# A change to a kernel

A Trainium2 kernel in raw Bass. Each change is traced through the code before it is run; then its result is given, and at the end why.

## The inputs

The reference program's inputs, by name, type and shape:

~~~text
x: float32 [3125, 256]
src: int32 [50000]
dst: int32 [50000]
edge_attr_2: float32 [50000, 2]
L0_gnn_W_forward: float32 [64, 256]
L0_gnn_W_reverse: float32 [64, 256]
L0_gnn_attn_forward: float32 [1, 4, 64]
L0_mix_Wq: float32 [4, 256, 256]
L0_mix_Wk: float32 [4, 256, 256]
L0_mix_Wv: float32 [4, 256, 256]
L0_mix_Wo: float32 [4, 256, 256]
L0_mix_bo: float32 [4, 256]
L0_mix_ln1_g: float32 [4, 256]
L0_mix_ln1_b: float32 [4, 256]
L0_mix_W1: float32 [4, 256, 1024]
L0_mix_b1: float32 [4, 1024]
L0_mix_W2: float32 [4, 1024, 256]
L0_mix_b2: float32 [4, 256]
L0_mix_ln2_g: float32 [4, 256]
L0_mix_ln2_b: float32 [4, 256]
L0_ffn_gate_w: float32 [256, 8]
L0_ffn_gate_b: float32 [8]
L0_ffn_W1: float32 [8, 256, 512]
L0_ffn_b1: float32 [8, 512]
L0_ffn_W2: float32 [8, 512, 256]
L0_ffn_b2: float32 [8, 256]
L1_gnn_weight: float32 [512, 256]
L1_gnn_bias: float32 [256]
L1_mix_w_qkv: float32 [256, 768]
L1_mix_b_qkv: float32 [768]
L1_mix_kln_g: float32 [32]
L1_mix_kln_b: float32 [32]
L1_mix_vln_g: float32 [32]
L1_mix_vln_b: float32 [32]
L1_mix_w1: float32 [256, 256]
L1_mix_b1: float32 [256]
L1_mix_w2: float32 [256, 256]
L1_mix_b2: float32 [256]
L1_ffn_Wr: float32 [256, 8]
L1_ffn_br: float32 [8]
L1_ffn_W1: float32 [8, 256, 256]
L1_ffn_b1: float32 [8, 256]
L1_ffn_g1: float32 [8, 256]
L1_ffn_be1: float32 [8, 256]
L1_ffn_m1: float32 [8, 256]
L1_ffn_v1: float32 [8, 256]
L1_ffn_W2: float32 [8, 256, 256]
L1_ffn_b2: float32 [8, 256]
L1_ffn_g2: float32 [8, 256]
L1_ffn_be2: float32 [8, 256]
L1_ffn_m2: float32 [8, 256]
L1_ffn_v2: float32 [8, 256]
L1_ffn_Wo: float32 [8, 256, 256]
L1_ffn_bo: float32 [8, 256]
~~~

## The kernel

This version passes the check below. Parts that the changes do not touch are left out, as marked.

~~~python
from contextlib import ExitStack, contextmanager
import concourse.bass as bass
from concourse import mybir
F32 = mybir.dt.float32
R32 = mybir.dt.float32r
I32 = mybir.dt.int32
ALU = mybir.AluOpType
ACT = mybir.ActivationFunctionType
AX = mybir.AxisListType
P = 128
D = 256
H = D // P
N = 3125
TP = 125
NT = N // TP
GT = 5
NG = NT // GT
# ... lines 18 to 20 left out
NCH = 400
RW = 100
RR = NCH // RW
CG = 10
NCG = NCH // CG
GC = CG // 2
PR = CG // 2
# ... lines 28 to 39 left out
    def __call__(self, instruction, by=1):
# ... lines 41 to 52 left out
def loop(engine, count, *tallies):
    start = [(t.base, t.n) for t, _ in tallies]
    with engine.Fori(0, count) as i:
# ... lines 56 to 71 left out
MW = MF + MH
# ... lines 73 to 76 left out
MSG_RING = 4
# ... lines 78 to 86 left out
X_FROM = 8
# ... lines 88 to 130 left out
def build(nc, ctx, a, out):
# ... lines 132 to 142 left out
    spill = dram("spill", (NCG, P, CG * MW))
# ... lines 144 to 209 left out
    pb = ctx.enter_context(nc.psum_tensor("pb", [P, 2, 512], F32))
# ... lines 211 to 260 left out
    xin = sb("xin", [TP, NT, D], F32, s3)
    ex = sb("ex", [P, NCH, MH], F32, s3)
    msg = sb("msg", [P, MSG_RING, CG, MW], F32, s3)
# ... lines 264 to 465 left out
        if m + 1 < 2 * NG:
            R_A[m + 1], F = F, F + 2
        R_B[m], F = F, F + 2
    def y_head(h):
        return Y_AGG + h + Y_ADDS[max(P_UNIT[b] for b in range(NPT) if P_TILE[b] <= h)]
    def y_unit(m):
        return Y_AGG + P_TILE[P_OF[m] + 1] + Y_ADDS[m]
    def d_done(m):
        return F_FFN1 + 4 + 4 * (m + 1)
    def first_tiles(m):
        return range(SUB[m % 2][1] - 1)
    def last_tile(m):
        return (SUB[m % 2][1] - 1,)
    def edge_group(n):
        return E_GROUPS[n]
    KV_GROUPS = {3 + k * 22 // (W_KV - 2): k for k in range(W_KV - 2)}
    def kv_group(n):
        return KV_GROUPS.get(n)
    def ret_bursts(m):
        first, last = [W_KV * UG + (W_RET - W_KV) * UG * i // (2 * NG) for i in (m, m + 1)]
        at = last - (last - first) // 2
        return range(first, at), range(at, last)
    def bursts(m):
        if m >= P_UNIT[NPT - 1]:
            return range(0), range(0)
        first, last = [W_RET * UG + (NGR - W_RET) * UG * i // P_UNIT[NPT - 1] for i in (m, m + 1)]
        at = first + (last - first) // 2
        return range(first, at), range(at, last)
    def chunk_landed(k):
        b = k % (UB * UG)
        return s[f"rw{b}"], (8 * NUN + 16 * len(range(b, NT, 4)) if b < 4 else past.get(f"rw{b}", 0)) + 16 * (k // (UB * UG) + 1)
    def chunk_used(k):
        n, c = divmod(k, UG)
        return (s["win_ps"], NPR + n + 1) if c == UG - 1 else (s["ch_used"], past["ch_used"] + n * (UG - 1) + c + 1)
    def groups_added(n):
        return NPR + PR + 2 * n
    C_SOFT, C_BIAS, T_BIAS = [], [], []
    for part in PARTS:
        T_BIAS.append(T_BIAS[-1] + 1 + 3 * len(PARTS[len(T_BIAS) - 1]) if T_BIAS else 0)
        C_SOFT.append((C_BIAS[-1] if C_BIAS else 0) + len(part) + 1)
        C_BIAS.append(C_SOFT[-1] + 1 + 3 * len(part))
    bias_items = [[(k, i) for k in range(len(part)) for i in range(3)] for part in PARTS]
    cw_parts = hn[:, :, :].rearrange("p t d -> p (t d)")
    unit_banks = [[pa[:, i] for i in range(3)], [pt[:, i] for i in range(2)]]
    kv_banks = [pg[:, 0], pb[:, 1]]
    ret_banks = [pg[:, 0], pt[:, 0]]
    s_banks, v_bank = [pb[:, 0], pt[:, 0]], pt[:, 1]
    tile_ring = [pa[:, 0], pa[:, 1], pa[:, 2]]
    up_ring = [pb[:, 0], pb[:, 1], pt[:, 0]]
    burst_banks = [pg[:, 0], pt[:, 1]]
    def tile_bank(m, i):
        return tile_ring[(y_unit(m) - y_unit(first_of(m)) + i) % len(tile_ring)]
    def up_bank(m, F):
        return up_ring[(F - F_A[first_of(m)]) % len(up_ring)]
    def burst_bank(n):
        return burst_banks[n % 2]
    def win_bank(n):
        return (kv_banks if n < W_KV else ret_banks)[n % 2]
    s = {}
    for n in ("stage x_ld edge_ld w_ld const pool_w dve_w dve_go act_go pe_go "
              "mvr sdr hn_ready t_ps t_hi t_lo y_ps y_used row_st "
              "settle_DVE settle_PE settle_Pool settle_SP settle_Activation gat0 gat1 msg_ready msg_st0 msg_st1 "
              "msg_ld0 msg_ld1 msg_one oh_ready wm_ready ax_ready win_ps win_used "
              "g_ps g_used out_st "
              "up_ps gf_done f_hi f_lo act_used "
              "sm_ld bo_ld b2_ready wq_ld wvo_ld w1_ld w2_ld wq_hi wq_lo bq_go bq_ps bq_ev w1_hi w1_lo b1_ps b1_ready w1b w2_hi w2_lo "
              "n_st n_rs n_ap n_T n_hi n_lo h_st h_rs h_ap h_T h_hi h_lo q_sm q_T q_hi q_lo m_ps m_add "
              "kp_ps k_ev qp_ps q_ev kmax km_T km_red km_d km_go bc_ps k_sub k_corr k_exp q_sub q_exp "
              "t_acc cs_up tn_go tn_T ta_go cx_ps cx_go mo_ps mo_hi mo_lo d_ps d_add "
              "xin_ld p6_ld lg_go ex_go cw_go e_ready "
              "t1_st0 t1_st1 t1_st2 t1_st3 t1_st4 z_ready p7_ld kv_go sq_go kv_ready pe7 dve7 g7 "
              "ra_ld ra_used ra_oh ra_mm ra_w rb_ld rb_in rb_oh rb_mm rb_w rb_sum "
              "cwt cwg_in row_go rw0 rw1 rw2 rw3 rw4 rw7 o1_ready "
              "p9_ld f_ld0 f_ld1 f_split bn_go act9").split():
        s[n] = sem(n)
    past = {}
    for new, old, value in (("e_ld0", "wq_ld", 128), ("e_ld1", "bo_ld", 128), ("e_ld2", "wvo_ld", 128), ("e_ld3", "sm_ld", 320 + 32 * NL),
                            ("row2_st0", "row_st", 32 * NG + 16), ("row2_st1", "x_ld", 32), ("x_ld1", "p7_ld", 0), ("x_ld2", "p9_ld", 0),
                            ("x_ld3", "f_ld0", 0), ("x_ld4", "f_ld1", 0), ("be6_ld", "w_ld", 48),
                            ("z_add", "tn_T", NL), ("z_ve", "cx_ps", NL), ("z_nr", "cx_go", NL), ("hot_w", "bq_ps", NL), ("b1_go", "bq_ev", NL), ("deg_used", "mo_ps", NL), ("lgt_ps", "km_red", NL * NG), ("lgt_go", "mo_hi", NL), ("us_hi", "bq_go", NL), ("us_lo", "km_go", NL * NG),
# ... lines 546 to 552 stand in the diff
                            ("cg_used", "d_add", GT * NL * NG), ("tr_hi", "q_hi", 3 * NG * NL)):
        s[new], past[new] = s[old], value
    block = ctx.enter_context(nc.Block())
    xg = a["x"].rearrange("(g t p) d -> g p t d", g=NG, p=TP)
    og = out.rearrange("(g t p) d -> g p t d", g=NG, p=TP)
    def x_loaded(g):
        return s[f"x_ld{g}"] if g else s["x_ld"]
    def by_rows(dst, src_):
        for rows in (slice(0, 112), slice(112, TP)):
            yield dst[rows], src_[rows]
    def stage_end(eng, n):
        eng.drain().then_inc(s["stage"], 1)
        eng.wait_ge(s["stage"], 5 * n)
    def settle(eng):
        eng.sem_inc(s["settle_" + eng.engine.name], 1)
    def slot_free(t, j):
        return t + (2, 0, 1, 1, 1)[j]
    def hi_lo_products(ps, lhs, rhs, first=True, last=True):
        for n, (l, r) in enumerate(((0, 0), (0, 1), (1, 0))):
            mm = nc.tensor.matmul(ps, lhs(l), rhs(r), start=first and n == 0, stop=last and n == 2)
        return mm
    class Bank:
        def __init__(self, ap):
            self.ap, self.used = ap, None
        def take(self, engine):
            if self.used:
                engine.wait_ge(*self.used)
            return self.ap
    def expert_of(values, u):
        return bass.ds(values[u], 1)
    def unit_experts(engine):
        return [v for i in range(0, NUN, 8) for v in nc.values_load_multi_w_load_instructions(
            uei[0:1, i:i + 8], engines=[engine], min_val=0, max_val=NE - 1,
            skip_runtime_bounds_check_because="stage 6 makes it with a minimum of NE - 1 from sums of comparisons")[1]]
    def hn_T(n):
        return gth[:, n % 2]
    def hot_b(g):
        return ohb[:, g % 2]
    def gate_rows(g):
        return hn2[0:TP] if g % 2 else hn
    spare_f = tmp88[:, :, :].rearrange("p a b -> p (a b)")
    tab_f = scan[:, 1].rearrange("p t e -> p (t e)")[:, 0:8 * NUN].rearrange("p (k c) -> p k c", k=4)
    idn = kk
    def yo_rows(u, i):
        return hn2[:, i, :] if u % 2 else yo[:, i, :]
    def cg_rows(t, k):
        return cg[:, t % 4 * 2 + k, :]
    y_banks = [[pa[:, 0], pa[:, 1]], [pa[:, 2], pg[:, 0]]]
    def group(l, g):
        return l * NG + g
    def zs(t, n):
        return z[:, t:t + n, :]
    def two(bank, n):
        return bank[0:TP, 0:n * D].rearrange("p (t d) -> p t d", t=n)
    def slot_start(l, g):
        return group(l, g) * 2 * FT
    def turned(bank, n):
        return bank[:, 0:n * 2 * P].rearrange("p (t h c) -> p h t c", t=n, h=H)[:, :, :, 0:TP]
    def mix_bank(l, g, p):
        return d_banks[(group(l, 0) * GT + 2) % 3] if g == 0 and p == 2 else (a_bank, b_bank, a_bank)[p]
    def bias_bank():
        return u_banks[1]
    HEAD_K, HEAD_Q = d_banks, [a_bank, b_bank, u_banks[0]]
    def spare(l, g):
        return (group(l, g) * GT + 2) % 3
    slots = [(l, g) for l in range(NL) for g in range(NG)]
    msg_first = [MSG_HEAD + sum(MSG_SLOT[b] for _, b in slots[:k]) for k in range(len(slots))]
    def rest_flag(eng):
        return eng.value_load(rest_i[0:1, 0:1], min_val=0, max_val=1)
    @block.sync
    def _(sp):
        sp.dma_start(wfr[:, 0, :], a["L0_gnn_W_forward"]).then_inc(s["w_ld"], 16)
        sp.dma_start(wfr[:, 1, :], a["L0_gnn_W_reverse"]).then_inc(s["w_ld"], 16)
        sp.dma_start(att[:, :], a["L0_gnn_attn_forward"][0]).then_inc(s["w_ld"], 16)
        row = RR * CH
        full = E // row
        part = E - full * row
        wide_ = full // 16 * 16
        srcs = src_r[:, :, :].rearrange("p r e -> p (r e)")
        dsts = dst_r[:, :, :].rearrange("p r e -> p (r e)")
        attrs = attr_r[:, :, :, :].rearrange("p r e c -> p (r e c)")
        def edge_rows(to, flat, first, n, at=0, size=row, k=1):
# ... lines 635 to 637 left out
        def pad_rows(to, flat, k=1):
# ... lines 639 to 641 left out
        def x_rows_load(g):
            for to, of in by_rows(x0[:, g * GT:(g + 1) * GT, :], xg[g]):
                sp.dma_start(to, of).then_inc(x_loaded(g), 16)
        x_rows_load(0)
        edge_rows(dsts, a["dst"], 0, wide_)
        edge_rows(srcs, a["src"], 0, wide_)
        x_rows_load(1)
        sp.wait_ge(s["const"], 1)
        edge_rows(dsts, a["dst"], wide_, full - wide_)
        edge_rows(dsts, a["dst"], full, 1, 0, part)
        edge_rows(srcs, a["src"], wide_, full - wide_)
        edge_rows(srcs, a["src"], full, 1, 0, part)
        pad_rows(srcs, a["src"])
        x_rows_load(2)
        edge_rows(attrs, flat_attr, 0, wide_, k=2)
        edge_rows(attrs, flat_attr, wide_, full - wide_, k=2)
        edge_rows(attrs, flat_attr, full, 1, 0, part, k=2)
        pad_rows(attrs, flat_attr, 2)
        for g in range(3, NG):
            x_rows_load(g)
        def layer_loads(l):
            sp.dma_start(wqkr[:, :, 0:D], a["L0_mix_Wq"][l].rearrange("(h p) n -> p h n", p=P)).then_inc(s["wq_ld"], 16)
            sp.dma_start(wqkr[:, :, D:2 * D], a["L0_mix_Wk"][l].rearrange("(h p) n -> p h n", p=P)).then_inc(s["wq_ld"], 16)
            sp.dma_start(bor[:, l % 2, :], a["L0_mix_bo"][l:l + 1]).then_inc(s["bo_ld"], 16)
            sp.dma_start(b2r[:, l % 2, :], a["L0_mix_b2"][l:l + 1].to_broadcast([2, D])).then_inc(s["bo_ld"], 16)
            sp.dma_start(wv[:, :, :], a["L0_mix_Wv"][l].rearrange("(h p) n -> p h n", p=P)).then_inc(s["wvo_ld"], 16)
            sp.dma_start(wo[:, :, :], a["L0_mix_Wo"][l].rearrange("(h p) n -> p h n", p=P)).then_inc(s["wvo_ld"], 16)
        def bias_load(l):
            sp.dma_start(w1r[:, :, :], a["L0_mix_W1"][l].rearrange("(h p) n -> p h n", p=P)).then_inc(s["w1b"], 16)
        layer_loads(0)
        for n, name in enumerate(("ln1", "ln2")):
            for to, part in ((lng, "_g"), (lnb, "_b")):
                for l in range(NL):
                    sp.dma_start(to[:, l, n, :], a["L0_mix_" + name + part][l].rearrange("(h p) -> p h", p=P),
                                 allow_slow_non_contiguous=True).then_inc(s["sm_ld"], 16)
        for l in range(NL):
            sp.dma_start(b1c[:, l, :], a["L0_mix_b1"][l].rearrange("(f p) -> p f", p=P),
                         allow_slow_non_contiguous=True).then_inc(s["sm_ld"], 16)
        bias_load(NL - 1)
        t0 = table0.rearrange("(g t p) c -> g p t c", g=NG, p=TP)
        for g in range(NG):
            sp.wait_ge(s["y_used"], g * GT + GT + 3)
            for to, of in by_rows(t0[g], trow[:, g * GT:(g + 1) * GT, :]):
                sp.dma_start(to, of).then_inc(s["row_st"], 16)
        sp.wait_ge(s["row_st"], 32 * NG + 16)
        stage_end(sp, 1)
        def up_load(l):
            sp.dma_start(w1r[:, :, :], a["L0_mix_W1"][l].rearrange("(h p) n -> p h n", p=P)).then_inc(s["w1_ld"], 16)
        def down_load(l):
            sp.dma_start(w2r[:, :, :], a["L0_mix_W2"][l].rearrange("(c p) n -> p c n", p=P)).then_inc(s["w2_ld"], 16)
        def store_message(i):
            sp.wait_ge(s["msg_ready"], i + 1)
            sp.dma_start(spill[i // 2][:, i % 2 * GC * MW:(i % 2 + 1) * GC * MW],
                         m2[:, i % 2].rearrange("p c f -> p (c f)")).then_inc(s[f"msg_st{i % 2}"], 16)
        down_load(0)
        for i in range(NL):
            l = NL - 1 - i
            sp.wait_ge(s["b1_ps"], i + 1)
            if l:
                bias_load(l - 1)
            sp.wait_ge(s["b1_ready"], i + 1)
            sp.dma_start(b1_rows[l].rearrange("(r c) -> r c", r=2), b1row[:, i % 2, :]).then_inc(s["sm_ld"], 16)
            sp.wait_ge(s["sm_ld"], 16 * 5 * NL + 32 * i + 16)
            sp.dma_start(b1t[:, l, :], b1_rows[l].rearrange("(f p) -> p f", p=P),
                         allow_slow_non_contiguous=True).then_inc(s["sm_ld"], 16)
        for k, (l, g) in enumerate(slots):
            if g == 0 and l + 1 < NL:
                sp.wait_ge(s["qp_ps"], 3 * NG * (l + 1))
                sp.wait_ge(s["kp_ps"], 3 * NG * (l + 1))
                sp.wait_ge(s["mo_ps"], l + 1)
                sp.wait_ge(s["b2_ready"], l)
                layer_loads(l + 1)
            for i in range(MSG_SLOT[g]):
                if i == 2 and g == NG - 1 and l + 1 < NL:
                    sp.wait_ge(s["up_ps"], F_LAYER * (l + 1))
                    up_load(l + 1)
                    sp.wait_ge(s["act_used"], F_LAYER * (l + 1) + 4)
                    down_load(l + 1)
                store_message(msg_first[k] + i)
        for b in range(2):
            sp.wait_ge(s[f"msg_st{b}"], 16 * NCG)
# ... lines 723 to 737 stand in the diff
                sp.wait_ge(s["ra_used"], n + 1)
                sp.dma_start(msg[:, 0].rearrange("p c f -> p (c f)"),
                             spill[bass.ds(n, 1)].rearrange("o p c -> p (o c)")).then_inc(s["ra_ld"], 16)
        stage_end(sp, 3)
        for e in range(NE):
            sp.dma_start(e2[:, e, :, :],
                         a["L0_ffn_W2"][e].rearrange("(c p) n -> p c n", p=P)).then_inc(s[f"e_ld{e // 2}"], 16)
            if e == 0:
                sp.dma_start(be6[:, :, :].rearrange("p e d -> p (e d)"),
                             a["L0_ffn_b2"].rearrange("(o e) d -> o (e d)", o=1).to_broadcast([P, NE * D])).then_inc(s["be6_ld"], 16)
                sp.dma_start(b1r[:, :, :], a["L0_ffn_b1"].rearrange("e (c p) -> p e c", p=P),
                             allow_slow_non_contiguous=True).then_inc(s["be6_ld"], 16)
            if e < NG:
                sp.wait_ge(s["hn_ready"], T_MOE + (e + 1) * GT + 1)
                for to, of in by_rows(table2.rearrange("(g t p) c -> g p t c", g=NG, p=TP)[e], gate_rows(e)[:, :, :]):
                    sp.dma_start(to, of).then_inc(s[f"row2_st{e % 2}"], 16)
        def p9(out_, in_):
            sp.dma_start(out_, in_).then_inc(s["p9_ld"], 16)
        for n in range(2):
            for k, name in enumerate(("g", "be", "m", "v", "b")):
                p9(bnraw[(n * 5 + k) * NE:(n * 5 + k + 1) * NE, :], a[f"L1_ffn_{name}{n + 1}"])
        def p7(out_, in_, slow=False):
            sp.dma_start(out_, in_, allow_slow_non_contiguous=slow).then_inc(s["p7_ld"], 16)
        sp.wait_ge(s["tab_go"], past["tab_go"] + 1)
        experts = unit_experts(mybir.EngineType.SP)
        def up_weights(u):
            if u >= 3:
                sp.wait_ge(s["us_lo"], past["us_lo"] + (u - 2) * MT)
            sp.dma_start(e1[:, u % 3, :, :], a["L0_ffn_W1"][expert_of(experts, u)].rearrange("o (h p) n -> p (o h) n", p=P)
                         ).then_inc(s[f"uw_ld{u % 3}"], 16)
        for u in range(4):
            up_weights(u)
        for u in range(NUN):
            if u + 4 < NUN:
                up_weights(u + 4)
            sp.wait_ge(s["yo_go"], past["yo_go"] + 2 * u + 2)
            if u == 0:
                p7(qw[:, :, :], a["L1_mix_w_qkv"].rearrange("(h p) n -> p h n", p=P))
                p7(bkv[:, :], a["L1_mix_b_qkv"].rearrange("(o n) -> o n", o=1).to_broadcast([TP, 3 * D]))
                for h in range(AH):
                    p7(bq[h % 4 * AD:h % 4 * AD + AD, h // 4:h // 4 + 1],
                       a["L1_mix_b_qkv"][h * 3 * AD:h * 3 * AD + AD].rearrange("(p o) -> p o", o=1), True)
                for n, part in enumerate("gb"):
                    of = a[f"L1_mix_kln_{part}"]
                    for b in range(P // AD):
                        p7(kcol[b * AD:(b + 1) * AD, n:n + 1], of.rearrange("(p o) -> p o", o=1), True)
                    p7(vrow[:, n, :], a[f"L1_mix_vln_{part}"].rearrange("(o n) -> o n", o=1).to_broadcast([P, AD]))
                p7(awr[:, :, :], a["L1_gnn_weight"][0:D].rearrange("(h p) n -> p h n", p=P))
                p7(aw[:, :, :], a["L1_gnn_weight"][D:2 * D].rearrange("(h p) n -> p h n", p=P))
                p7(mraw[:, 0:H, :], a["L1_mix_w1"].rearrange("(h p) n -> p h n", p=P))
                p7(mraw[:, H:2 * H, :], a["L1_mix_w2"].rearrange("(h p) n -> p h n", p=P))
                p7(mb1[:, :], a["L1_mix_b1"].rearrange("(h p) -> p h", p=P), True)
        p7(bs2[:, 0, :], a["L1_mix_b2"].rearrange("(o n) -> o n", o=1).to_broadcast([TP, D]))
        p7(bs2[:, 1, :], a["L1_gnn_bias"].rearrange("(o n) -> o n", o=1).to_broadcast([TP, D]))
        def token_rows(t):
            if t >= 4:
                sp.wait_ge(s["cg_used"], past["cg_used"] + t - 3)
            sp.dma_start(cg_rows(t, 0)[0:TP], ytok[t * TP:(t + 1) * TP, :]).then_inc(s[f"cg_ld{t % 4}"], 16)
        for i in range(4):
            sp.wait_ge(s[f"yo_st{i}"], past[f"yo_st{i}"] + 16 * (NUN // 2))
        for n in range(NT + TABLE_LAG):
            if n < NT:
                token_rows(n)
            t = n - TABLE_LAG
            if t < 0:
                continue
            sp.wait_ge(s["y_used"], 3 + Y_TAB + t + 1)
            for to, of in by_rows(table1[t * TP:(t + 1) * TP], trow1[:, t % GT, :, :].rearrange("p k d -> p (k d)").bitcast(F32)):
                sp.dma_start(to, of).then_inc(s[f"t1_st{t % GT}"], 16)
        p9(gwf[:, :, :], a["L1_ffn_Wr"].rearrange("(h p) e -> p h e", p=P))
        p9(lgb[:, :], a["L1_ffn_br"].rearrange("(o e) -> o e", o=1).to_broadcast([TP, NE]))
        def expert_loads(w):
            if w:
                sp.wait_ge(s["f_split"], 2 * w)
            for k, name in enumerate(("W1", "W2", "Wo")):
                sp.dma_start(fraw[:, k * H:(k + 1) * H, :],
                             a["L1_ffn_" + name][w % NE].rearrange("(h p) n -> p h n", p=P)).then_inc(s["f_ld0"], 16)
        def store_part(b):
            for g in PARTS[b]:
                sp.wait_ge(s["y_used"], 3 + y_unit(max(m for m in range(NM) if UNIT_LIST[m][1] == g)) + SUB[1][1])
                for to, of in by_rows(og[g], z[:, g * GT:(g + 1) * GT, :]):
                    sp.dma_start(to, of).then_inc(s["out_st"], 16)
# ... lines 820 to 830 left out
    def _(pool):
# ... lines 832 to 858 left out
        stage_end(pool, 1)
        def fetch(i):
            if i >= 2:
                pool.wait_ge(s["msg_ready"], i - 1)
            if i >= 1:
                pool.wait_ge(s[f"gat{(i - 1) % 2}"], 16 * GC * ((i - 1) // 2 + 1))
            for c in range(GC):
                pool.indirect_dma_start(out=gat[:, i % 2, c, :], out_offset=None, in_=table0,
                                        in_offset=bass.IndirectOffsetOnAxis(ap=srcT[:, i * GC + c:i * GC + c + 1], axis=0)
                                        ).then_inc(s[f"gat{i % 2}"], 16)
        def n_root(l, g, part):
            first, n = SUB[part]
            j = slice(first, first + n)
            pool.wait_ge(s["n_st"], 2 * group(l, g) + part + 1)
            me.link(pool, nc.gpsimd.tensor_tensor(n_rs[:, j], n_ve[:, j], mhalf[:, j], ALU.pow))
            nc.gpsimd.tensor_tensor(n_nr[:, j], n_nm[:, j], n_rs[:, j], ALU.mult).then_inc(s["n_rs"], 1)
        def h_root(l, g, part):
            first, n = SUB[part]
            j = slice(first, first + n)
            pool.wait_ge(s["h_st"], 2 * group(l, g) + part + 1)
            me.link(pool, nc.gpsimd.tensor_tensor(h_rs[:, j], h_ve[:, j], mhalf[:, j], ALU.pow))
            nc.gpsimd.tensor_tensor(h_nr[:, j], h_nm[:, j], h_rs[:, j], ALU.mult).then_inc(s["h_rs"], 1)
        me(nc.gpsimd.memset(mhalf[:, :], -0.5))
        me(nc.gpsimd.memset(quarter[:, :], 0.25))
        me(nc.gpsimd.memset(hk[:, :, :, D:KW + 1], 1.0))
        me.join(pool)
        pool.nop().then_inc(s["const"], 1)
        def fetch_next(i):
            if i + 2 < 2 * NCG:
                fetch(i + 2)
        for part in range(2):
            n_root(0, 0, part)
        fetch(0)
        fetch(1)
        for g in range(NG):
            if g + 1 < NG:
                for part in range(2):
                    n_root(0, g + 1, part)
        for l in range(NL):
            more = l + 1 < NL
            if l:
                n_root(l, NG - 1, 1)
            for part in range(2):
                h_root(l, 0, part)
            for g in range(NG):
                i = msg_first[group(l, g)]
                if more and g:
                    n_root(l + 1, g - 1, 1)
                fetch_next(i)
                if g + 1 < NG:
                    for part in range(2):
                        h_root(l, g + 1, part)
                fetch_next(i + 1)
                if more:
                    n_root(l + 1, g, 0)
                for n in range(2, MSG_SLOT[g]):
                    fetch_next(i + n)
        stage_end(pool, 2)
        def ones_column(n):
            b = n % MSG_RING
            pool.wait_ge(s[f"msg_ld{b}"], past.get(f"msg_ld{b}", 0) + 16 * (n // MSG_RING + 1))
            nc.gpsimd.memset(msg[:, b, :, MF:MF + 1], 1.0).then_inc(s["msg_one"], 1)
        nc.gpsimd.memset(acc[:, 0:2, :], 0.0).then_inc(s["const"], 1)
        ones_column(0)
        ones_column(1)
        def weigh_hots(n):
            if n == 0:
                pool.wait_ge(s["act_go"], 1 + MH)
            pool.wait_ge(s["oh_ready"], n + 1)
            for at in (slice(0, 4), slice(4, CG)):
                if n >= 2:
                    pool.wait_ge(s["win_ps"], (n - 2) * PR + at.stop // 2)
                cols = slice(n * CG + at.start, n * CG + at.stop)
                k = at.stop - at.start
                nc.gpsimd.tensor_tensor(ohx[:, n % 2, at, 0:MH - 1, :], ohd[:, n % 2, at, :].bitcast(F32).unsqueeze(2).to_broadcast([P, k, MH - 1, W]),
                                        ex[:, cols, 0:MH - 1].unsqueeze(3).to_broadcast([P, k, MH - 1, W]),
                                        ALU.mult).then_inc(s["wm_ready"], 1)
        for n in range(NCG):
            weigh_hots(n)
            if n + 2 < NCG:
# ... lines 939 to 947 stand in the diff
        me(nc.gpsimd.memset(bnh[:, :, :], -0.5))
        me(nc.gpsimd.iota(idi[:, :], pattern=[[TP, NT]], base=1, channel_multiplier=1))
        me(nc.gpsimd.iota(spare_i[:, :], pattern=[[P, 2 * NUN]], base=2 * N, channel_multiplier=1))
        me.join(pool)
        me(nc.gpsimd.affine_select(out=tri[:, :, :], in_=tri[:, :, :], compare_op=ALU.is_ge, fill=0.0,
                                   base=-1, pattern=[[1, NE], [-1, NE]], channel_multiplier=0))
        me(nc.gpsimd.affine_select(out=um[:, :], in_=um[:, :], compare_op=ALU.is_ge, fill=0.0,
                                   base=-1, pattern=[[1, TP]], channel_multiplier=-1))
        me.join(pool)
        pool.nop().then_inc(s["const"], 1)
        stage_end(pool, 3)
        for n in range(NT + 3):
            if n < NT:
                pool.wait_ge(s["g_used"], n + 1)
                nc.gpsimd.tensor_tensor(z[:, n, :], z[:, n, :], gout[:, n % 2, :], ALU.add).then_inc(s["z_add"], 1)
            if n >= 3:
                t = n - 3
                pool.wait_ge(s["z_ve"], past["z_ve"] + 2 * (t + 1))
                me.link(pool, nc.gpsimd.tensor_tensor(rs6[:, 2, t:t + 1], rs6[:, 0, t:t + 1], mhalf[:, 0:1], ALU.pow))
                me.join(pool)
                nc.gpsimd.tensor_tensor(rs6[:, 3, t:t + 1], rs6[:, 1, t:t + 1], rs6[:, 2, t:t + 1], ALU.mult).then_inc(s["z_nr"], 1)
        for b in range(2):
            pool.wait_ge(s[f"row2_st{b}"], past[f"row2_st{b}"] + 32 * len(range(b, NG, 2)))
        pool.wait_ge(s["tab_go"], past["tab_go"] + 2)
        def scatter(u):
            for i in range(2):
                pool.wait_ge(s["yo_go"], past["yo_go"] + 2 * u + i + 1)
                pool.indirect_dma_start(out=ytok, out_offset=bass.IndirectOffsetOnAxis(ap=dest[:, 2 * u + i:2 * u + i + 1], axis=0),
                                        in_=yo_rows(u, i), in_offset=None
                                        ).then_inc(s[f"yo_st{u % 2 * 2 + i}"], 16)
        for u in range(NUN):
            if u >= 2:
                pool.wait_ge(s["xg_T"], past["xg_T"] + u - 1)
            for i in range(2):
                pool.indirect_dma_start(out=xtok[:, u % 2 * 2 + i, :], out_offset=None, in_=table2,
                                        in_offset=bass.IndirectOffsetOnAxis(ap=tabi[:, 2 * u + i:2 * u + i + 1], axis=0)
                                        ).then_inc(s[f"xg_ld{u % 2}"], 16)
            if u == 4:
                pool.wait_ge(s["bn_go"], 1)
                nc.gpsimd.tensor_tensor(bnp[:, :, 3, :], bnp[:, :, 3, :], bnh[:, :, :], ALU.pow).then_inc(s["bn_go"], 1)
            if u == 3:
                pool.wait_ge(s["tab_go"], past["tab_go"] + 3)
            if u >= 3:
                scatter(u - 3)
        for u in range(NUN - 3, NUN):
            scatter(u)
        for i in range(4):
            pool.wait_ge(s[f"yo_st{i}"], past[f"yo_st{i}"] + 16 * (NUN // 2))
        for t in range(NT):
            if t >= 4:
                pool.wait_ge(s["cg_used"], past["cg_used"] + t - 3)
            pool.dma_start(cg_rows(t, 1)[0:TP], ytok[N + t * TP:N + (t + 1) * TP, :]).then_inc(s[f"cg2_ld{t % 4}"], 16)
        with pool.If(rest_flag(pool) == 1):
            for j in range(GT):
                pool.wait_ge(s[f"t1_st{j}"], 32 * NG)
            with pool.Fori(0, NU) as n:
                pool.wait_ge(s["rb_in"], n + 1)
                settle(pool)
                for c in range(UC):
                    pool.indirect_dma_start(out=x_rows[:, 0, c, :].bitcast(F32), out_offset=None, in_=table1,
                                            in_offset=bass.IndirectOffsetOnAxis(ap=idx1[:, c:c + 1], axis=0)
                                            ).then_inc(s["rb_ld"], 16)
            pool.wait_ge(s["rb_sum"], 1)
        def fetch_groups(groups):
            for k in range(groups.start * UG, groups.stop * UG):
                if k >= UB * UG:
                    pool.wait_ge(*chunk_used(k - UB * UG))
                n, c = divmod(k, UG)
                at = edge_group(n) * UG + c
                pool.indirect_dma_start(out=x_rows[:, n % UB, c, :].bitcast(F32), out_offset=None, in_=table1,
                                        in_offset=bass.IndirectOffsetOnAxis(ap=srcT[:, at:at + 1], axis=0)
                                        ).then_inc(s[f"rw{k % (UB * UG)}"], 16)
        def out_root(h):
            t = TILES[h]
            pool.wait_ge(s["sq_go"], 2 * NT + h + 1)
            nc.gpsimd.tensor_tensor(ssr[:, t:t + 1], ss[:, t:t + 1], w_half[:, :], ALU.pow).then_inc(s["row_go"], 1)
        def row_root(h):
            t = TILES[h]
            pool.wait_ge(s["mvr"], Q_FFN1 + h + 1)
            me.link(pool, nc.gpsimd.tensor_tensor(w_rs[:, t:t + 1], w_ve[:, t:t + 1], w_half[:, :], ALU.pow))
# ... lines 1028 to 1057 left out
    def _(pe):
# ... lines 1059 to 1388 left out
        for n in range(NCG):
            b = n % 2
            pe.wait_ge(s["msg_one"], n + 1)
            for q in range(PR):
                pe.wait_ge(s["wm_ready"], 2 * n + (1 if q < 2 else 2))
                pe.wait_ge(s["ax_ready"], n * PR + q + 1)
                if n:
                    pe.wait_ge(s["win_used"], (n - 1) * PR + q + 1)
                if q == 0:
                    if n >= 2:
                        pe.wait_ge(s["deg_used"], past["deg_used"] + (n - 1) * PR)
                    hots = ohd[:, b].rearrange("p (q k) w -> p q k w", k=2)
                    for k in range(2):
                        nc.tensor.matmul(pt[0:MF + 1, b, 0:PR * W].rearrange("p (q w) -> p q w", q=PR), ohd_one[:, :], hots[:, :, k, :],
                                         start=k == 0, stop=k == 1)
                for c in (2 * q, 2 * q + 1):
                    last = nc.tensor.matmul(wbank[q][0:MF + 1, 0:MH * W], msg[:, n % MSG_RING, c, 0:MF + 1],
                                            ohx[:, b, c].rearrange("p k w -> p (k w)"), start=c == 2 * q, stop=c == 2 * q + 1)
                last.then_inc(s["win_ps"], 1)
        with pe.If(rest_flag(pe) == 1):
            pe.wait_ge(s["win_used"], NPR)
            with pe.Fori(0, NCG * NW) as w:
                for c in range(CG):
                    pe.wait_ge(s["ra_oh"], w * CG + (c + 1))
                    nc.tensor.matmul(pb[0:MF + 1, 0, 0:MH * WS], msg[:, 0, c, 0:MF + 1],
                                     ohr.rearrange("p k w -> p (k w)"), start=c == 0, stop=c == CG - 1)
                    nc.tensor.matmul(pg[0:MF + 1, 0, 0:WS], msg[:, 0, c, 0:MF + 1], ohs[:, :],
# ... lines 1416 to 1424 left out
        def x_cols(g, u, k, r):
            first, n = SUB[u]
            return xT[r][:, bass.ds(g, 1) if not isinstance(g, int) else slice(g, g + 1), k,
# ... lines 1428 to 1537 left out
        with pe.If(rest_flag(pe) == 1):
            with pe.Fori(0, NU * NT) as w:
# ... lines 1540 to 1545 left out
        def chunk_sums(q, to):
# ... lines 1547 to 1553 left out
            last.then_inc(s["win_ps" if c == UG - 1 else "ch_used"], 1)
# ... lines 1555 to 1760 left out
    def _(act):
# ... lines 1762 to 1859 left out
        def w1_upper(l):
            act.wait_ge(*((s["w1_ld"], 16 * l) if l else (s["w1b"], 16 * NL)))
# ... lines 1862 to 1866 left out
        def w2_upper(l):
            act.wait_ge(s["w2_ld"], 16 * (l + 1))
# ... lines 1869 to 1968 left out
        for n in range(NCG):
            b = n % 2
            act.wait_ge(s["oh_ready"], n + 1)
            for q in range(PR):
                if n >= 2:
                    act.wait_ge(s["win_ps"], (n - 2) * PR + q + 1)
# ... lines 1975 to 2072 left out
        def unit_hidden(F, f, to, n, func, bias, scale=1.0, free=None, bank=None):
# ... lines 2074 to 2076 left out
            of = pb[:, f % 2] if bank is None else bank
            nc.scalar.activation(gf[:, f % 2, 0:n], of[:, 0:n], func, bias=bias, scale=scale).then_inc(s["gf_done"], 1)
# ... lines 2079 to 2175 left out
    def _(dve):
# ... lines 2177 to 2222 left out
        def x_stats(g):
# ... lines 2224 to 2231 left out
            of = slice(g * GT, (g + 1) * GT)
            me(nc.vector.tensor_scalar(x_nm[:, of], x_mv[:, of, 0], -1.0, None, ALU.mult))
            me.join(dve)
            nc.vector.tensor_scalar(x_ve[:, of], x_mv[:, of, 1], EPS, None, ALU.add).then_inc(s["mvr"], 1)
# ... lines 2236 to 2332 left out
        def zt(t, n=1):
            part = z[:, t:t + n, :] if isinstance(t, int) else z[:, bass.ds(t, n), :]
            return part.rearrange("p o d -> p (o d)") if n == 1 else part
        def tile_of(x, t, lo, hi):
            part = x[:, t:t + 1, lo:hi] if isinstance(t, int) else x[:, bass.ds(t, 1), lo:hi]
# ... lines 2338 to 2542 left out
        def score_max(k):
            first, last = (msg_first[group(k, 0)] if k else 0), (msg_first[group(k + 1, 0)] if k + 1 < NL else 2 * NCG)
# ... lines 2545 to 2732 left out
        def window_starts(n):
            return nc.values_load_multi_w_load_instructions(
                base_i[0:1, n * PR:(n + 1) * PR], engines=[mybir.EngineType.DVE], min_val=0, max_val=N - 1,
                skip_runtime_bounds_check_because="stage 1 clamps every window's start to 0..N - 1")[1]
        def add_windows(n, starts):
            for q, at in enumerate(starts):
                dve.wait_ge(s["win_ps"], n * PR + q + 1)
                if n * PR + q:
                    dve.wait_ge(s["win_used"], n * PR + q)
                nc.vector.tensor_tensor(acc[:, 0:MH, bass.ds(at, W)], acc[:, 0:MH, bass.ds(at, W)],
                                        wbank[q][0:MF + 1, 0:MH * W].rearrange("p (k n) -> p k n", k=MH),
                                        ALU.add).then_inc(s["win_used"], 1)
                if n * PR + q:
                    dve.wait_ge(s["deg_used"], past["deg_used"] + n * PR + q)
                degrees = acc[:, MH:MH + 1, bass.ds(at, W)].rearrange("p o n -> p (o n)")
                nc.vector.tensor_tensor(degrees, degrees, pt[0:MF + 1, n % 2, q * W:(q + 1) * W], ALU.add).then_inc(s["deg_used"], 1)
                if q == 1 and n + 2 < NCG:
                    dve.wait_ge(s["wm_ready"], 2 * (n + 1))
                    dve.wait_ge(s["ax_ready"], (n + 1) * PR)
                    one_hots(n + 2)
                if q == 1 and n + 1 < NCG:
                    following = window_starts(n + 1)
            return following if n + 1 < NCG else None
# ... lines 2756 to 2759 left out
        for n in range(NCG):
# ... lines 2761 to 2768 left out
        dve.nop().then_inc(s["win_used"], PR)
        def rest_one_hots(k, column, nodes, one_hot, free, ready):
            dve.wait_ge(free, k + 1)
            settle(dve)
            nc.vector.tensor_tensor(one_hot[:, 0:TP], nodes[:, 0:TP], restT[:, bass.ds(column, 1)].to_broadcast([P, TP]),
                                    ALU.is_equal).then_inc(ready, 1)
        with dve.If(rest_flag(dve) == 1):
            mr = Tally(s["ra_w"])
            dve.nop().then_inc(s["ra_mm"], 1)
            with loop(dve, NCG, (mr, 2 + (CG + 3) * NW)) as n:
# ... lines 2779 to 2782 left out
                mr(nc.vector.memset(msg[:, 0, :, MF:MF + 1], 1.0))
# ... lines 2784 to 2786 left out
                with loop(dve, NW, (mr, CG + 3)) as w:
                    for c in range(CG):
                        dve.wait_ge(s["ra_mm"], (n * NW + w) * CG + (c + 1))
                        settle(dve)
                        mr.link(dve, nc.vector.tensor_tensor(ohs[:, :], iow[:, :], restT[:, bass.ds(n * CG + c, 1)].to_broadcast([P, WS]),
                                                             ALU.is_equal))
                        nc.vector.tensor_tensor(ohr, ohs[:, :].unsqueeze(1).to_broadcast([P, MH, WS]),
                                                ex[:, bass.ds(n * CG + c, 1), :].rearrange("p o h -> p (o h)").unsqueeze(2).to_broadcast([P, MH, WS]),
# ... lines 2795 to 2797 left out
                    at = acc[:, 0:MH, bass.ds(w * WS, WS)]
                    mr(nc.vector.tensor_tensor(at, at, pb[0:MF + 1, 0, 0:MH * WS].rearrange("p (k n) -> p k n", k=MH), ALU.add))
                    at = acc[:, MH:MH + 1, bass.ds(w * WS, WS)].rearrange("p o n -> p (o n)")
# ... lines 2801 to 3083 left out
        def window_start(n):
            b = max(b for b in range(NPT) if E_STARTS[b] <= n)
            first, end = E_STARTS[b], E_STARTS[b + 1]
            if (n - first) % 10 == 0:
                k = min(10, end - n)
                regs = nc.values_load_multi_w_load_instructions(
                    slot_i[0:1, edge_group(n):edge_group(n) + k], engines=[mybir.EngineType.DVE], min_val=0, max_val=NT - 1,
                    skip_runtime_bounds_check_because="stage 1 makes it from a count of NT - 1 comparisons")[1]
# ... lines 3092 to 3094 left out
        def add_group(n, sums):
            at, g = window_start(n), edge_group(n)
            dve.wait_ge(s["win_ps"], NPR + n + 1)
            dve.wait_ge(s["win_used"], groups_added(n))
            for k in range(2):
                to = acc1[:, k:k + NT, :][:, bass.ds(at, 1), :].rearrange("p o d -> p (o d)")
# ... lines 3101 to 3126 left out
        with dve.If(rest_flag(dve) == 1):
            mr = Tally(s["rb_w"])
            dve.nop().then_inc(s["rb_mm"], 1)
            with loop(dve, NU, (mr, 1 + 2 * NT)) as n:
                dve.wait_ge(s["rb_mm"], n * (NT * UC) + 1)
                settle(dve)
                nc.vector.tensor_copy(idx1[:, :], srcT[:, bass.ds(n * UC, UC)]).then_inc(s["rb_in"], 1)
# ... lines 3134 to 3137 left out
                with loop(dve, NT, (mr, 2)) as w:
# ... lines 3139 to 3142 left out
                    at_ = acc1[:, bass.ds(w, 1), :].rearrange("p o d -> p (o d)")
# ... lines 3144 to 3378 left out
~~~

## The check

Each version is built for the chip and then run in the instruction-level simulator with its race detector on. The run must end, and the outputs must be finite and agree with the reference within bounds. A version can fail by a data race, a semaphore race, a deadlock, NaN or inf, wrong values, a read of memory that it has not written, or a refusal by the build. The simulator fills memory that was never written with NaN and refuses most reads of bytes that still belong to an earlier tile.

## Change 1, to the kernel above

~~~diff
--- before.py
+++ after.py
@@ -546,7 +546,7 @@
                             ("tab_go", "tn_go", NL), ("acc1_0", "ta_go", NL), ("xg_ld0", "gat0", 16 * GC * NCG), ("xg_ld1", "gat1", 16 * GC * NCG),
                             ("xg_T", "n_T", 3 * NG * NL), ("xg_up", "n_hi", 3 * NG * NL),
                             ("yo_go", "m_add", 3 * NG * NL), ("uw_ld0", "msg_st0", 16 * NCG), ("uw_ld1", "msg_st1", 16 * NCG), ("uw_ld2", "msg_ld0", 4 * NCG), ("msg_ld2", "w1_ld", 48), ("msg_ld3", "w2_ld", 64),
-                            ("cg_ld0", "w1_ld", 48 + 4 * NCG), ("cg_ld1", "w2_ld", 64 + 4 * NCG), ("cg_ld2", "msg_ld1", 4 * NCG), ("cg_ld3", "xin_ld", 32),
+                            ("cg_ld0", "w1_ld", 48 + 4 * NCG), ("cg_ld1", "w2_ld", 64 + 4 * NCG), ("cg_ld2", "msg_ld1", 4 * NCG), ("cg_ld3", "xin_ld", 32 * NG),
                             ("rw5", "gat0", 16 * GC * NCG + 16 * NUN), ("rw6", "gat1", 16 * GC * NCG + 16 * NUN), ("ch_used", "bc_ps", NL * NG),
                             ("yo_st0", "rw0", 0), ("yo_st1", "rw1", 0), ("yo_st2", "rw2", 0), ("yo_st3", "rw3", 0),
                             ("cg2_ld0", "rw0", 8 * NUN), ("cg2_ld1", "rw1", 8 * NUN), ("cg2_ld2", "rw2", 8 * NUN), ("cg2_ld3", "rw3", 8 * NUN),
@@ -723,15 +723,16 @@
         stage_end(sp, 2)
         for b in range(MSG_RING):
             sp.dma_start(msg[:, b].rearrange("p c f -> p (c f)"), spill[b]).then_inc(s[f"msg_ld{b}"], 16)
-        for to, of in by_rows(xin[:, :, :], a["x"].rearrange("(t p) d -> p t d", p=TP)):
-            sp.dma_start(to, of).then_inc(s["xin_ld"], 16)
         sp.dma_start(gw6[:, :, :], a["L0_ffn_gate_w"].rearrange("(h p) e -> p h e", p=P)).then_inc(s["p6_ld"], 16)
         sp.dma_start(lgb6[:, :], a["L0_ffn_gate_b"].rearrange("(o e) -> o e", o=1).to_broadcast([TP, NE])).then_inc(s["p6_ld"], 16)
-        with sp.Fori(1, NCG // MSG_RING) as i:
-            for b in range(MSG_RING):
-                sp.wait_ge(s["win_ps"], (i * MSG_RING + (b - MSG_RING + 1)) * PR)
-                sp.dma_start(msg[:, b].rearrange("p c f -> p (c f)"),
-                             spill[bass.ds(i * MSG_RING + b, 1)].rearrange("o p c -> p (o c)")).then_inc(s[f"msg_ld{b}"], 16)
+        for n in range(MSG_RING, NCG):
+            b = n % MSG_RING
+            sp.wait_ge(s["win_ps"], (n - MSG_RING + 1) * PR)
+            sp.dma_start(msg[:, b].rearrange("p c f -> p (c f)"), spill[n]).then_inc(s[f"msg_ld{b}"], 16)
+            if b == MSG_RING - 1 and n // MSG_RING <= NG:
+                g = n // MSG_RING - 1
+                for to, of in by_rows(xin[:, g * GT:(g + 1) * GT, :], xg[g]):
+                    sp.dma_start(to, of).then_inc(s["xin_ld"], 16)
         with sp.If(rest_flag(sp) == 1):
             sp.wait_ge(s["win_ps"], NPR)
             with sp.Fori(0, NCG) as n:
@@ -939,9 +940,9 @@
                 ones_column(n + 2)
             if n < X_FROM:
                 continue
-            if n == X_FROM:
-                pool.wait_ge(s["xin_ld"], 32)
             for t in range((n - X_FROM) * NT // (NCG - X_FROM), (n - X_FROM + 1) * NT // (NCG - X_FROM)):
+                if t % GT == 0:
+                    pool.wait_ge(s["xin_ld"], 32 * (t // GT + 1))
                 me(nc.gpsimd.tensor_tensor(z[:, t, :], z[:, t, :], xin[:, t, :], ALU.add))
         me(nc.gpsimd.memset(tri[:, :, :], 1.0))
         me(nc.gpsimd.memset(um[:, :], 1.0))
~~~

### Trace

1. The diff, hunk by hunk.
- Hunk 1: the base of `cg_ld3` on the semaphore `xin_ld` goes from 32 to `32 * NG` = 160.
- Hunk 2a: the SP load of all of `xin` (two DMAs, 32 counts on `xin_ld`) before the message loop goes away.
- Hunk 2b: the `sp.Fori(1, NCG // MSG_RING)` becomes a Python loop over n = 4..39. It touches `msg`, `spill`, `win_ps`, `msg_ld0..3`, and adds `xin` loads by group of five tiles, two DMAs each on `xin_ld`.
- Hunk 3: the Pool's single wait `xin_ld` >= 32 becomes a wait of `32 * (t // GT + 1)` at each t divisible by 5.

2. Message loads. With NCG = 40, PR = 5 and MSG_RING = 4, the old wait was `(i * MSG_RING + (b - MSG_RING + 1)) * PR`, which with n = 4i + b is (n - 3) * 5. The new wait is `(n - MSG_RING + 1) * PR`, the same number. At n = 4 it is 5, at n = 20 it is 85, at n = 39 it is 180. `Fori(1, 10)` covered n = 4..39, as the range does. `spill[n]` with a Python integer has the form of `spill[b]` in the prologue. Each `msg_ld{b}` receives 1 + 9 = 10 loads, 160 counts, equal to `4 * NCG`, the base in `("uw_ld2", "msg_ld0", 4 * NCG)`. This part is unchanged in meaning.

3. Which trips load `xin`? The condition `b == MSG_RING - 1 and n // MSG_RING <= NG` holds at n = 7, 11, 15, 19, 23, giving g = 0, 1, 2, 3, 4. At n = 27 the quotient is 6 and it stops. Five groups with two DMAs each give 10 * 16 = 160 counts, which matches the new `cg_ld3` base.

4. Addresses and operands. `xg` is `"(g t p) d -> g p t d"`, so tile g * 5 + t, partition p holds node (g * 5 + t) * 125 + p. The old pattern `"(t p) d -> p t d"` gives the same node. `by_rows` cuts rows 0..111 and 112..124. The source and destination shapes are [112, 5, 256] and [13, 5, 256], the same form as `x_rows_load`. All 25 tiles are written once, so no byte of `xin` stays unwritten.

5. Can the Pool wait for a load that SP cannot issue? The tile range is `(n - X_FROM) * NT // (NCG - X_FROM)`, with 32 as divisor.
- n = 8: range(0, 0). n = 9: t = 0, wait 32. n = 15: range(5, 6), t = 5, wait 64. n = 22: t = 10, wait 96. n = 28: t = 15, wait 128. n = 34: t = 20, wait 160.
- SP issues g = 0 after `win_ps` >= 20, g = 1 after 40, g = 2 after 60, g = 3 after 80, g = 4 after 100.
- Before the Pool's wait at n = 9 it has passed `weigh_hots(9)`, whose second half waits `win_ps` >= 7 * 5 + 5 = 40. So the load of g = 0 does not depend on that wait. At n = 15 the figure is 70, against 40 for g = 1; at n = 34 it is 165, against 100 for g = 4. No cycle closes here.

6. What does `xin_ld` >= 32 at t = 0 prove? It is meant to say that both DMAs of g = 0 have landed. The question is whether g = 1's DMAs can already be counting on the same semaphore.
- SP issues g = 0 at n = 7 and then goes on. Its next waits are `sp.wait_ge(s["win_ps"], ...)` at 25, 30, 35, 40 for n = 8..11. None is on `xin_ld`.
- Does `win_ps` >= 40 imply that g = 0 landed? `win_ps` = 40 means the windows of message groups n = 0..7 are multiplied. The PE needs `wm_ready` for n up to 7, which `weigh_hots(7)` supplies. The Pool's `xin_ld` wait comes after `weigh_hots(9)`. So nothing in the path to 40 contains a wait on `xin_ld`.
- Hence g = 1's two DMAs may be issued before the Pool has met 32, with no wait on `xin_ld` between the two groups.

7. Does the queue order save it, since all come from SP? The Trainium skill's DMA page says completion is not FIFO per issuing engine, and that two in-flight DMAs sharing one semaphore let a wait for the first be filled by the second's early counts. The 13-row piece makes this concrete: 13 is the slowest dimension, so k = 13, and by that page the sequencer posts the remaining 3 counts at once. For example, no wait on `xin_ld` separates the groups, and to the race detector counts from g = 1 can stand in for counts of g = 0 in the wait for 32. The suspicion stands.

8. Does it recur?
- At t = 5 the wait is 64. g = 2 needs `win_ps` >= 60, reached with group n = 11; that needs `weigh_hots(11)`, which follows only the Pool's wait for 32. The Pool's wait for 64 follows `weigh_hots(15)`, which needs 70. So no wait on `xin_ld` orders g = 2's counts after g = 1's.
- At t = 10 the wait is 96, and g = 3 and g = 4 may be issued after 80 and 100, while the Pool has passed `weigh_hots(22)` at 105. The same ambiguity holds.
- At t = 15 the wait is 128, with g = 4's counts also able to meet it. Only the last wait, 160, asks for every count ever issued in this phase and is unambiguous.

9. Contrast with neighbouring loads. The old wait was for 32 out of 32, a full total. `x_loaded(g)` gives every group of x rows in stage 1 its own semaphore, and `msg_ld{b}` is refilled only after `win_ps` shows the former contents used, which follows `ones_column`'s wait on the earlier load. `xin_ld` has neither a semaphore per group nor a wait before the next issue.

10. Remaining places. The later alias `cg_ld3` starts from 160, and the Pool's wait for 160 precedes its `stage_end(pool, 3)`, so tokens counted afterwards begin from a settled value. The added instructions on SP and Pool are plain DMAs and waits. `xin` keeps its size, so no space changes. No line printed shows another reader of `xin`.

11. Weighing. Values, addresses, totals and the absence of a cycle hold. The fault is that the Pool's partial waits at 32, 64, 96 and 128 can be met by increments of different, mutually unordered DMAs on one semaphore. The ambiguous wait comes first at t = 0, with groups 0 and 1. It rests on orderings alone, not on a lucky timing. The forecast is a semaphore race on `xin_ld`.

Verdict before the run: it fails with a semaphore race (chance of passing: 9 in 100).

### Result

The version failed with a semaphore race.

~~~text
SemaphoreRace: Pool (I-2881) waits for semaphore $209 xin_ld >= 32, which can be met by SP (I-369) (incremented it to 32) and also by SP (I-379) (incremented it to 64): on hardware the wait may pass after either.
~~~

## Trying a fix

Step 6 found it: Pool's `xin_ld` >= 32 can be met by SP's I-369, which closes group 0, or I-379, which closes group 1. A repair must order each group after the previous group's counts. One SP wait also covers 64, 96 and 128 without more semaphores.

~~~diff
--- before.py
+++ after.py
@@ -732,4 +732,6 @@
             if b == MSG_RING - 1 and n // MSG_RING <= NG:
                 g = n // MSG_RING - 1
+                if g:
+                    sp.wait_ge(s["xin_ld"], 32 * g)
                 for to, of in by_rows(xin[:, g * GT:(g + 1) * GT, :], xg[g]):
                     sp.dma_start(to, of).then_inc(s["xin_ld"], 16)
~~~

Group g is now issued only after all `32 * g` earlier counts, so its increments follow every increment that Pool's earlier waits count. The total stays 160, as `cg_ld3` expects. SP waits only for DMAs that it has already issued, so no cycle forms. The remaining risk is a second fault hidden by the first, in the unrolled message loop or in left-out lines; since the loop keeps its old thresholds, that risk looks small. Chance of passing: 92 in 100.

The patched version passed the check.

The pass confirms that the check finds no race or deadlock once each group waits for the earlier counts; the patched version was not run on a chip. The patch cures the fault. The order that the try says a repair must make is one of several: a semaphore per group, or each group's issue ordered after the Pool's wait for the groups before it, would also keep the rule. With the patch, SP's later message loads also stand behind the new wait. The split loads and the later `cg_ld3` base are kept; no run tested any hunk alone.

## Why change 1 failed

The rule comes from the message: a wait must not be satisfiable by increments that nothing orders after it or after those it counts. The kernel before the change also counted its `xin` DMAs on one semaphore, but its wait of 32 was their full total, so no further `xin` load could fill it.

A chip can be harmed: the Trainium skill's DMA page says a later DMA's early engine completions can fill an earlier one's count, and records stale data from it on trn2. Harm to this kernel: not run.

The trace in hindsight. The forecast was right. Step 6 decided it, by showing that no printed wait on `xin_ld` lies on the path to `win_ps` 40, and step 7 linked that to engine-wise counting. The message confirms only the wait for 32. The ambiguity that step 8 names at 64, 96 and 128 is not reported, and the patched version orders those waits too. Its pass also bears out step 5's finding of no deadlock and agrees with the count of 160. Step 6 did lean on left-out lines: the PE also waits on `ax_ready`, and the lines that count `ax_ready` and `oh_ready` are not printed. The message bears the step out.

To carry over. When one bulk load with a single full-total wait is split into groups counting on one semaphore, and waits then ask for only part of the total, check that each group's DMAs are issued only after the earlier counts have all arrived or after the wait that counts them has passed, or that each group has its own semaphore.
